# A change to a kernel

A Trainium2 kernel in Tile for eight cores. Each change is traced through the code before it is run; then its result is given, and at the end why.

## The inputs

From the reference program:

~~~python
kernel_name = 'mk_flamingo_gated_d1_seqx_r8_37eb9a'
~~~

The reference program's inputs, by name, type and shape, before any split over the cores:

~~~text
x: bfloat16 [8, 100, 128]
ctx_512: bfloat16 [8, 1444, 64]
g_xattn: bfloat16 [1]
g_ffn: bfloat16 [1]
L0_xattn_Wq: bfloat16 [128, 1024]
L0_xattn_Wk: bfloat16 [64, 1024]
L0_xattn_Wv: bfloat16 [64, 1024]
L0_xattn_Wo: bfloat16 [1024, 128]
L0_xattn_bo: bfloat16 [128]
L0_ffn_w_gate: bfloat16 [352, 128]
L0_ffn_w_up: bfloat16 [352, 128]
L0_ffn_w_down: bfloat16 [128, 352]
~~~

## The kernel

This version passes the check below.

~~~python
import math
from concourse import bass, mybir
from concourse.masks import make_identity
F32 = mybir.dt.float32
BF16 = mybir.dt.bfloat16
F16 = mybir.dt.float16
I32 = mybir.dt.int32
ALU = mybir.AluOpType
ACT = mybir.ActivationFunctionType
AX = mybir.AxisListType
ET = mybir.EngineType
NB, N, D = 8, 100, 128
M, C = 1444, 64
MT, MR = 11, 36
IF = 352
IS = IF // 8
ALL = ("core_a", "core_b", "hbm")
def input_shard_spec():
    return {
        "x": (ALL, None, None),
        "ctx_512": (ALL, None, None),
        "L0_ffn_w_gate": (ALL, None),
        "L0_ffn_w_up": (ALL, None),
    }
def b3(ap):
    return ap.rearrange("p (b k) -> p b k", k=16)
def kernel(tc, ins, outs):
    nc = tc.nc
    out = outs[0]
    x, ctx = ins["x"], ins["ctx_512"]
    V, S, G, T = nc.vector, nc.scalar, nc.gpsimd, nc.tensor
    with (
        tc.sbuf_pool(name="cst", bufs=1) as cp,
        tc.sbuf_pool(name="wrk", bufs=2) as wp,
        tc.psum_pool(name="ps", bufs=1) as pp,
        tc.manual_schedule(engines={ET.PE, ET.DVE, ET.Activation, ET.Pool, ET.SP}),
    ):
        def sb(shape, dt, name):
            return cp.tile(shape, dt, name=name)
        def ms(shape, dt, name):
            return pp.tile(shape, dt, name=name, tag="ms", bufs=2)
        x_sb = sb([N, D], BF16, "x_sb")
        ctx_c = sb([128, MT, C], BF16, "ctx_c")
        wq = sb([128, 1024], BF16, "wq")
        wk = sb([64, 1024], BF16, "wk")
        wv = sb([64, 1024], BF16, "wv")
        wo = sb([128, 8, D], BF16, "wo")
        tl = sb([128, C + 1], BF16, "tl")
        wgu = sb([2 * IS, D], BF16, "wgu")
        wd = sb([128, IF], BF16, "wd")
        gb = sb([128, 2], BF16, "gb")
        bo = sb([N, D], BF16, "bo")
        warm = sb([128, 512], BF16, "warm")
        wkTz = sb([128, 8, 2, 2, C], BF16, "wkTz")
        wv_bd = sb([128, 8, 128], BF16, "wv_bd")
        ctxT = sb([128, 7, 128], BF16, "ctxT")
        ctxa = sb([128, MT, C + 1], BF16, "ctxa")
        NAT = 6
        ats = [sb([128, 832], BF16, f"at{k}") for k in range(NAT)]
        cst = sb([128, 3], F32, "cst")
        nc.sync.dma_start(out=x_sb[:], in_=x[0])
        S.dma_start(out=wq[:, 0:256], in_=ins["L0_xattn_Wq"][:, 0:256])
        S.preload_act_table_set("natural_log_exp_and_others")
        nc.sync.dma_start(out=wk[:, 0:256], in_=ins["L0_xattn_Wk"][:, 0:256])
        nc.sync.dma_start(out=ctx_c[:], in_=ctx[0, 0 : 128 * MT, :].rearrange("(p t) c -> p t c", t=MT))
        V.memset(warm[:], 0.0)
        V.memset(wkTz[:, 0:2], 0.0)
        V.memset(tl[:], 0.0)
        V.memset(tl[0:MR, C : C + 1], 1.0)
        V.memset(tl[64 : 64 + MR, C : C + 1], 1.0)
        V.memset(cst[:, 0:1], 1e-5)
        V.memset(cst[:, 1:2], math.log(1e12))
        nc.sync.dma_start(out=tl[0:MR, 0:C], in_=ctx[0, 128 * MT : M, :])
        nc.sync.dma_start(out=tl[64 : 64 + MR, 0:C], in_=ctx[0, 128 * MT : M, :])
        nc.sync.dma_start(out=wk[:, 256:1024], in_=ins["L0_xattn_Wk"][:, 256:1024])
        nc.sync.dma_start(out=wq[:, 256:1024], in_=ins["L0_xattn_Wq"][:, 256:1024])
        ident = sb([128, 128], BF16, "ident")
        make_identity(nc, ident[:])
        ident16 = sb([128, 128], F16, "ident16")
        G.tensor_copy(out=ident16[:], in_=ident[:])
        V.memset(ctxT[64:128, 5:7, :], 0.0)
        V.memset(wkTz[:, 2:8], 0.0)
        G.memset(ctxa[:, :, C : C + 1], 1.0)
        for k in range(NAT):
            G.memset(ats[k][:, 600:832], 0.0)
        G.tensor_copy(out=ctxa[:, :, 0:C], in_=ctx_c[:])
        nc.sync.dma_start(out=wv[:], in_=ins["L0_xattn_Wv"][:, :])
        nc.sync.dma_start(out=wo[:], in_=ins["L0_xattn_Wo"].rearrange("(p d) e -> d p e", d=128))
        nc.sync.dma_start(out=wd[:], in_=ins["L0_ffn_w_down"][:, :])
        nc.sync.dma_start(out=wgu[0:IS], in_=ins["L0_ffn_w_gate"][:, :])
        nc.sync.dma_start(out=wgu[IS : 2 * IS], in_=ins["L0_ffn_w_up"][:, :])
        G.dma_start(out=gb[:, 0:1], in_=ins["g_xattn"][:].partition_broadcast(128))
        G.dma_start(out=gb[:, 1:2], in_=ins["g_ffn"][:].partition_broadcast(128))
        G.dma_start(out=bo[:], in_=ins["L0_xattn_bo"][:].partition_broadcast(N))
        G.memset(wv_bd[:], 0.0)
        wps = pp.tile([128, 512], F32, name="wps", tag="sc", bufs=2)
        for _ in range(6):
            T.matmul(wps[:], warm[:, 0:128], warm[:], start=True, stop=True)
        def ln_stats(srcs, name):
            k = len(srcs)
            sts = wp.tile([N, 6 * k], F32, name=name + "_st")
            for j, a in enumerate(srcs):
                V.bn_stats(out=sts[:, 6 * j : 6 * j + 6], in_=a)
            mv = wp.tile([N, 2], F32, name=name + "_mv")
            V.bn_aggr(out=mv[:], in_=sts[:])
            ln = wp.tile([N, 1], F32, name=name + "_ln")
            S.activation(out=ln[:], in_=mv[:, 1:2], func=ACT.Ln, bias=cst[0:N, 0:1])
            return mv, ln
        qt = sb([128, 4, 400], F16, "qt")
        xlT = sb([128, N], F16, "xlT")
        st = {}
        vcopy, scopy = V.tensor_copy, S.copy
        mv1, ln1 = ln_stats([x_sb[:]], "l1")
        rstd1 = wp.tile([N, 1], F32, name="rstd1")
        S.activation(out=rstd1[:], in_=ln1[:], func=ACT.Exp, scale=-0.5)
        def wk_tr(p0, p1):
            t = ms([128, 8, C], BF16, "wktp")
            for p in range(p0, p1):
                T.transpose(t[:, p - p0, :], wk[:, 128 * p : 128 * p + 128], ident[0:64, 0:64])
            st["wkt"] = t
        def wk_ev(p0, p1, r, cpy):
            n = p1 - p0
            sl = slice(64 * r, 64 * r + 64)
            cpy(out=wkTz[sl, p0:p1, r], in_=st["wkt"][sl, 0:n, :].unsqueeze(2).to_broadcast([64, n, 2, C]))
        wk_tr(0, 2)
        wk_ev(0, 2, 0, scopy)
        wk_ev(0, 2, 1, scopy)
        xl = sb([N, D], F16, "xl")
        V.tensor_scalar(out=xl[:], in0=x_sb[:], scalar1=mv1[:, 0:1], scalar2=rstd1[:], op0=ALU.subtract, op1=ALU.mult)
        def fill(n):
            for _ in range(n):
                T.matmul(wps[:, 0:128], warm[:, 0:128], warm[:, 0:128], start=True, stop=True)
        fill(3)
        cpp = pp.tile([128, 5, 128], BF16, name="cpp", tag="sc", bufs=2)
        def ctx_tr(g0, g1):
            for g in range(g0, g1):
                T.transpose(cpp[:, g, :], ctx_c[:, 2 * g : 2 * g + 2, :].rearrange("p t c -> p (t c)"), ident[:])
        xlT_p = pp.tile([128, N], F16, name="xlT_p", tag="pv1", bufs=1)
        T.transpose(xlT_p[:], xl[:], ident16[0:N, 0:N])
        vcopy(out=xlT[:], in_=xlT_p[:])
        ctx_tr(0, 1)
        fill(2)
        scopy(out=ctxT[:, 0:1, :], in_=cpp[:, 0:1, :])
        qT0 = sb([128, 2, N], F16, "qT0")
        q0p = [pp.tile([128, N], F32, name=f"q0p{j}", tag=f"pv{j}", bufs=1) for j in range(2)]
        for j in range(2):
            T.matmul(q0p[j][:], wq[:, 128 * j : 128 * j + 128], xlT[:], start=True, stop=True)
            (vcopy, scopy)[j](out=qT0[:, j], in_=q0p[j][:])
        ctx_tr(1, 5)
        qp0 = [ms([128, 2, N], F32, f"qp0{j}") for j in range(2)]
        for j in range(2):
            for r in range(2):
                T.matmul(
                    qp0[j][:, r, :], wkTz[:, j, r].rearrange("p two c -> p (two c)"), qT0[:, j], start=True, stop=True
                )
            (vcopy, scopy)[j](out=qt[:, 0, 200 * j : 200 * j + 200], in_=qp0[j][:].rearrange("p h n -> p (h n)"))
        def ctx_rest():
            c2 = pp.tile([128, 2, 128], BF16, name="c2", tag="pv0", bufs=1)
            T.transpose(c2[0:64, 0, :], ctx_c[:, 10, :], ident[:])
            T.transpose(c2[0:64, 1, 0:MR], tl[0:MR, 0:C], ident[0:MR, 0:MR])
            vcopy(out=ctxT[:, 1:5, :], in_=cpp[:, 1:5, :])
            vcopy(out=ctxT[0:64, 5, :], in_=c2[0:64, 0, :])
            vcopy(out=ctxT[64:128, 5, 0:MR], in_=c2[0:64, 1, 0:MR])
            vcopy(out=ctxT[64:128, 6, 64 : 64 + MR], in_=c2[0:64, 1, 0:MR])
        ctx_rest()
        fill(4)
        def q_mm(q):
            t = ms([128, 2, N], F32, "qmp")
            for j in range(2):
                T.matmul(t[:, j, :], wq[:, 256 * q + 128 * j : 256 * q + 128 * j + 128], xlT[:], start=True, stop=True)
            st["qmp"] = t
        def q_ev(q):
            qT = wp.tile([128, 2, N], F16, name="qT")
            vcopy(out=qT[:], in_=st["qmp"][:])
            st["qT"] = qT
        def qt_mm(q):
            t = ms([128, 4, N], F32, "qtp")
            for h in range(4):
                T.matmul(
                    t[:, h, :], wkTz[:, 2 * q + h // 2, h % 2].rearrange("p two c -> p (two c)"), st["qT"][:, h // 2, :],
                    start=True, stop=True,
                )
            st["qtp"] = t
        def qt_ev(q):
            vcopy(out=qt[:, q, :], in_=st["qtp"][:].rearrange("p h n -> p (h n)"))
        NG = 6
        def score(i):
            q, g = divmod(i, NG)
            sc = pp.tile([128, 1024], F32, name="sc", tag="sc", bufs=2)
            T.matmul(sc[:, 112:512], ctxT[0:64, g, :], qt[0:64, q, :], start=True, stop=True)
            if g < 5:
                w = 400
                T.matmul(sc[:, 512:912], ctxT[64:128, g, :], qt[64:128, q, :], start=True, stop=True)
            else:
                w = 200
                T.matmul(sc[:, 512:712], ctxT[64:128, 5, :], qt[64:128, q, 0:200], start=True, stop=False)
                T.matmul(sc[:, 512:712], ctxT[64:128, 6, :], qt[64:128, q, 200:400], start=False, stop=True)
            S.activation(out=ats[i % NAT][:, 0 : 400 + w], in_=sc[:, 112 : 512 + w], func=ACT.Exp, scale=0.125)
        pv = {}
        def pvmm(i):
            q, g = divmod(i, NG)
            at = ats[i % NAT]
            if g == 0:
                pv[q] = [pp.tile([128, 4, C + 1], F32, name=f"pv{r}", tag=f"pv{r}", bufs=1) for r in range(2)]
            for u in range(2):
                t = 2 * g + u
                for h in range(4):
                    for r in range(2):
                        sl = slice(64 * r, 64 * r + 64)
                        if t < MT:
                            o = u * 400 + h * N
                            rhs = ctxa[sl, t, :]
                        else:
                            if h // 2 != r:
                                continue
                            o = 400 + (h % 2) * N
                            rhs = tl[sl, :]
                        T.matmul(
                            pv[q][r][:, h, :], at[sl, o : o + 128], rhs, start=t == 0 and h == 0, stop=t >= MT - 1,
                            skip_group_check=True,
                        )
        xacc = [sb([N, D + 1], F32, f"xacc{k}") for k in range(5)]
        wvo = sb([128, 8, D + 1], F16, "wvo")
        tg = sb([128, 2], F32, "tg")
        def fin_a(q, eng=None):
            sB = wp.tile([N, 4, C + 1], F32, name="sB")
            vcopy(out=sB[:], in_=pv[q][1][0:N])
            s = wp.tile([N, 4, C + 1], F32, name="s")
            V.tensor_tensor(out=s[:], in0=pv[q][0][0:N], in1=sB[:], op=ALU.add)
            rec = wp.tile([N, 4, 1], F32, name="rec")
            V.reciprocal(out=rec[:], in_=s[:, :, C : C + 1])
            on = wp.tile([N, 4, C], F16, name="on")
            (eng or G).tensor_tensor(out=on[:], in0=s[:, :, 0:C], in1=rec[:].to_broadcast([N, 4, C]), op=ALU.mult)
            st["on"] = on
        def fin_b(q):
            otp = ms([128, 2, N], F16, "otp")
            for j in range(2):
                T.transpose(otp[:, j, :], st["on"][:, 2 * j : 2 * j + 2].rearrange("p h c -> p (h c)"), ident16[0:N, 0:N])
            st["otp"] = otp
        def fin_be(q):
            ot = wp.tile([128, 2, N], F16, name="ot")
            vcopy(out=ot[:], in_=st["otp"][:])
            st["ot"] = ot
        def fin_c(q):
            acc = ms([N, D + 1], F32, "acc")
            for j in range(2):
                T.matmul(acc[:], st["ot"][:, j, :], wvo[:, 2 * q + j, :], start=j == 0, stop=j == 1)
            st["acc"] = acc
        def fin_ce(q):
            V.scalar_tensor_tensor(
                out=xacc[q + 1][:], in0=st["acc"][:], scalar=tg[0:N, 0:1], in1=xacc[q][:], op0=ALU.mult, op1=ALU.add
            )
        def dummy(n):
            t = pp.tile([128, 512], F32, name="dum", tag="sc", bufs=2)
            for _ in range(n):
                T.matmul(t[:], warm[:, 0:128], warm[:], start=True, stop=True)
        def fin_last():
            p0, p1 = pv[3]
            sB, s_, rec, on, ot = [], [], [], [], []
            otp = ms([128, 2, N], F16, "otp")
            acc = ms([N, D + 1], F32, "acc")
            for j in range(2):
                hs = slice(2 * j, 2 * j + 2)
                sB.append(wp.tile([N, 2, C + 1], F32, name=f"lsB{j}"))
                scopy(out=sB[j][:], in_=p1[0:N, hs])
            for j in range(2):
                hs = slice(2 * j, 2 * j + 2)
                s_.append(wp.tile([N, 2, C + 1], F32, name=f"ls{j}"))
                V.tensor_tensor(out=s_[j][:], in0=p0[0:N, hs], in1=sB[j][:], op=ALU.add)
            for j in range(2):
                rec.append(wp.tile([N, 2, 1], F32, name=f"lrec{j}"))
                V.reciprocal(out=rec[j][:], in_=s_[j][:, :, C : C + 1])
            for j in range(2):
                on.append(wp.tile([N, 2, C], F16, name=f"lon{j}"))
                V.tensor_tensor(out=on[j][:], in0=s_[j][:, :, 0:C], in1=rec[j][:].to_broadcast([N, 2, C]), op=ALU.mult)
            dummy(4)
            for j in range(2):
                T.transpose(otp[:, j, :], on[j][:].rearrange("p h c -> p (h c)"), ident16[0:N, 0:N])
            for j in range(2):
                ot.append(wp.tile([128, N], F16, name=f"lot{j}"))
                (scopy, vcopy)[j](out=ot[j][:], in_=otp[:, j, :])
                T.matmul(acc[:], ot[j][:], wvo[:, 6 + j, :], start=j == 0, stop=j == 1)
            for o in (slice(0, 64), slice(64, D + 1)):
                V.scalar_tensor_tensor(
                    out=xacc[4][:, o], in0=acc[:, o], scalar=tg[0:N, 0:1], in1=xacc[3][:, o], op0=ALU.mult, op1=ALU.add
                )
        def wv_tr():
            t = ms([128, 8, C], BF16, "wvtp")
            for p in range(8):
                T.transpose(t[:, p, :], wv[:, 128 * p : 128 * p + 128], ident[0:64, 0:64])
            st["wvt"] = t
        def wv_ev(r):
            sl = slice(64 * r, 64 * r + 64)
            vcopy(out=wv_bd[sl, :, C * r : C * r + C], in_=st["wvt"][sl])
        def wvo_mm(hf):
            t = ms([128, 4, D], F32, "wvp")
            for k in range(4):
                T.matmul(t[:, k, :], wv_bd[:, 4 * hf + k, :], wo[:, 4 * hf + k, :], start=True, stop=True)
            st["wvp"] = t
        def wvo_ev(hf):
            hs = slice(4 * hf, 4 * hf + 4)
            sm = wp.tile([128, 4, 1], F32, name="sm")
            V.tensor_reduce(out=sm[:, :, 0], in_=st["wvp"][:], axis=AX.X, op=ALU.add)
            V.scalar_tensor_tensor(
                out=wvo[:, hs, 0:D], in0=sm[:].to_broadcast([128, 4, D]), scalar=-1.0 / D, in1=st["wvp"][:],
                op0=ALU.mult, op1=ALU.add,
            )
            V.tensor_scalar(out=wvo[:, hs, D : D + 1], in0=sm[:], scalar1=1.0 / D, scalar2=None, op0=ALU.mult)
        def gates():
            e2, e3, e4 = (sb([128, 2], F32, f"e{k}") for k in (2, 3, 4))
            yield S.activation(out=e2[:], in_=gb[:], func=ACT.Exp, scale=2.0)
            yield V.tensor_scalar(out=e3[:], in0=e2[:], scalar1=1.0, scalar2=None, op0=ALU.add)
            yield V.reciprocal(out=e4[:], in_=e3[:])
            yield V.tensor_scalar(out=tg[:], in0=e4[:], scalar1=-2.0, scalar2=1.0, op0=ALU.mult, op1=ALU.add)
            xb = sb([N, D], F32, "xb")
            yield V.scalar_tensor_tensor(out=xb[:], in0=bo[:], scalar=tg[0:N, 0:1], in1=x_sb[:], op0=ALU.mult, op1=ALU.add)
            sx = sb([N, 6], F32, "sx")
            yield V.bn_stats(out=sx[:], in_=xb[:])
            mx = sb([N, 2], F32, "mx")
            yield V.bn_aggr(out=mx[:], in_=sx[:])
            G.tensor_copy(out=xacc[0][:, D : D + 1], in_=mx[:, 0:1])
            yield G.tensor_scalar(out=xacc[0][:, 0:D], in0=xb[:], scalar1=mx[:, 0:1], scalar2=None, op0=ALU.subtract)
        def e2m1(ex, v):
            return V.tensor_scalar(out=ex, in0=v.bitcast(I32), scalar1=0x7F800000, scalar2=None, op0=ALU.bitwise_and)
        def magic(mg, ex):
            return V.tensor_scalar(out=mg, in0=ex.bitcast(F32), scalar1=96.0, scalar2=96.0, op0=ALU.mult, op1=ALU.max)
        def wquant(src, rows, nblk, dst, nm):
            w = nblk * 16
            am, sc, rs, rt = (sb([128, nblk], F32, nm + k) for k in ("am", "sc", "rs", "rt"))
            xn = sb([128, w], F32, nm + "xn")
            ex = sb([128, w], I32, nm + "ex")
            mg, t, qq = (sb([128, w], BF16, nm + k) for k in ("_mg", "_t", "_qq"))
            R = slice(0, rows)
            yield V.tensor_reduce(out=am[R], in_=b3(src), axis=AX.X, op=ALU.max, apply_absolute_value=True)
            yield V.tensor_scalar(out=sc[R], in0=am[R], scalar1=1.0 / 6.0, scalar2=1e-12, op0=ALU.mult, op1=ALU.max)
            yield V.reciprocal(out=rs[R], in_=sc[R])
            yield V.tensor_scalar(out=rt[R], in0=rs[R], scalar1=1.0 - 2.0**-15, scalar2=None, op0=ALU.mult)
            yield G.tensor_tensor(out=b3(xn[R]), in0=b3(src), in1=rt[R].unsqueeze(2).to_broadcast([rows, nblk, 16]), op=ALU.mult)
            yield e2m1(ex[R], xn[R])
            yield magic(mg[R], ex[R])
            yield V.tensor_tensor(out=t[R], in0=xn[R], in1=mg[R], op=ALU.add)
            yield V.tensor_tensor(out=qq[R], in0=t[R], in1=mg[R], op=ALU.subtract)
            yield G.tensor_tensor(out=b3(dst), in0=b3(qq[R]), in1=sc[R].unsqueeze(2).to_broadcast([rows, nblk, 16]), op=ALU.mult)
        wguq = sb([2 * IS, D], F16, "wguq")
        wdq = sb([128, IF], BF16, "wdq")
        wguT = sb([128, 2 * IS], F16, "wguT")
        wall = sb([128, NB, 2 * IS], F16, "wall")
        wdT = sb([128, 4, D], BF16, "wdT")
        qg = wquant(wgu[:], 2 * IS, 8, wguq[:], "wg")
        qd = wquant(wd[:], 128, 22, wdq[:], "wd")
        CH = [(0, 96), (96, 80), (176, 96), (272, 80)]
        def wgu_tr():
            t = ms([128, 2 * IS], F16, "wgtp")
            T.transpose(t[:], wguq[:], ident16[0 : 2 * IS, 0 : 2 * IS])
            st["wgt"] = t
        def wgu_ev():
            vcopy(out=wguT[:], in_=st["wgt"][:])
        def wd_tr():
            t = ms([128, 4, D], BF16, "wdtp")
            for k, (o, w) in enumerate(CH):
                T.transpose(t[0:w, k, :], wdq[:, o : o + w], ident[:])
            st["wdt"] = t
        def wd_ev():
            t = st["wdt"]
            vcopy(out=wdT[0:96, 0:4:2], in_=t[0:96, 0:4:2])
            vcopy(out=wdT[0:80, 1:4:2], in_=t[0:80, 1:4:2])
        mine = sb([N, D], BF16, "mine")
        every = sb([N, NB, D], BF16, "every")
        with tc.collective(replica_groups=[list(range(8))], shared_outs=[wall[:], every[:]], sems=2) as cc:
            s_w, s_o = cc.sems
            inc = {}
            def wsend():
                inc["w"] = cc.remote_dma_broadcast_einops(wall[:], wguT[:], remote_sem=s_w, repeat="R p f -> S p R f")
                cc.wait_inc(s_w, inc["w"], acquire=[wall[:]])
            pre, post = {}, {}
            gt = gates()
            nx = lambda *gs: [lambda g=g: next(g) for g in gs]
            def at_pre(i, *fs):
                pre.setdefault(i, []).extend(fs)
            def at_post(i, *fs):
                post.setdefault(i, []).extend(fs)
            at_post(0, lambda: wk_tr(2, 8))
            at_pre(1, lambda: wk_ev(2, 8, 0, vcopy))
            at_post(1, lambda: q_mm(1))
            at_pre(2, lambda: q_ev(1), lambda: wk_ev(2, 8, 1, vcopy))
            at_pre(3, *nx(qg, gt))
            at_post(3, lambda: qt_mm(1), lambda: q_mm(2))
            at_pre(4, lambda: qt_ev(1), lambda: q_ev(2), *nx(qg, gt))
            at_pre(5, *nx(qg, gt, qd))
            at_post(5, wv_tr)
            at_pre(6, lambda: wv_ev(0), lambda: wv_ev(1), *nx(qg, qg, gt))
            at_post(6, lambda: qt_mm(2), lambda: q_mm(3))
            at_pre(7, lambda: qt_ev(2), lambda: q_ev(3), *nx(qd))
            at_pre(8, lambda: fin_a(0), *nx(qd, gt))
            at_pre(9, *nx(qg, qd, qd, gt, qg))
            at_post(9, lambda: qt_mm(3), lambda: wvo_mm(0))
            at_pre(10, lambda: qt_ev(3), *nx(qg, gt, qg, qg, gt))
            at_pre(11, lambda: wvo_ev(0))
            at_post(11, lambda: fin_b(0), lambda: wvo_mm(1))
            at_pre(12, lambda: fin_be(0), *nx(qd, qd))
            at_pre(13, lambda: wvo_ev(1))
            at_post(13, lambda: fin_c(0), wgu_tr)
            at_pre(14, wgu_ev, wsend, lambda: fin_ce(0), lambda: fin_a(1))
            at_pre(15, *nx(qd, qd))
            at_pre(16, *nx(qd))
            at_post(17, lambda: fin_b(1), wd_tr)
            at_pre(18, lambda: fin_be(1), wd_ev)
            at_post(18, lambda: fin_c(1))
            at_pre(19, lambda: fin_ce(1))
            at_pre(20, lambda: fin_a(2, V))
            at_post(21, lambda: fin_b(2))
            at_pre(22, lambda: fin_be(2))
            at_post(22, lambda: fin_c(2))
            at_pre(23, lambda: fin_ce(2))
            pend = []
            NI = 4 * NG
            for i in range(NI):
                score(i)
                pend.append(i)
                for f in pre.get(i, []):
                    f()
                n = 0
                while pend and n < 2:
                    lag = 3 if pend[0] % NG == 0 and pend[0] else 2
                    if i < pend[0] + lag:
                        break
                    pvmm(pend.pop(0))
                    n += 1
                for f in post.get(i, []):
                    f()
            for k in pend:
                pvmm(k)
            fin_last()
            xc = xacc[4]
            H2 = [slice(0, 64), slice(64, 128)]
            sq = sb([N, D], F32, "sq")
            ss = sb([N, 1], F32, "ss")
            S.activation(out=sq[:], in_=xc[:, 0:D], func=ACT.Square, accum_out=ss[:])
            ln2, r12, rstd2 = (sb([N, 1], F32, k) for k in ("ln2", "r12", "rstd2"))
            S.activation(out=ln2[:], in_=ss[:], func=ACT.Ln, scale=1.0 / D, bias=cst[0:N, 0:1])
            S.activation(out=r12[:], in_=ln2[:], func=ACT.Exp, scale=-0.5, bias=cst[0:N, 1:2])
            S.activation(out=rstd2[:], in_=ln2[:], func=ACT.Exp, scale=-0.5)
            S.preload_act_table_set("silu_and_others")
            x1 = sb([N, D], F32, "x1")
            G.tensor_scalar(out=x1[:], in0=xc[:, 0:D], scalar1=xc[:, D : D + 1], scalar2=None, op0=ALU.add)
            class Q:
                def __init__(z, src, dst, nblk, nm):
                    w = nblk * 16
                    z.src, z.dst = src, dst
                    z.am, z.sc, z.rs, z.s2 = (sb([N, nblk], F32, nm + k) for k in ("am", "sc", "rs", "s2"))
                    z.xn = sb([N, w], F32, nm + "xn")
                    z.ex = sb([N, w], I32, nm + "ex")
                    z.mg, z.t, z.q = (sb([N, w], BF16, nm + k) for k in ("_mg", "_t", "_qq"))
                    z.bc = lambda a: a.unsqueeze(2).to_broadcast([N, nblk, 16])
                    z.dsc = z.sc
                def red(z):
                    V.tensor_reduce(out=z.am[:], in_=b3(z.src), axis=AX.X, op=ALU.max, apply_absolute_value=True)
                def scl(z, clamp):
                    V.tensor_scalar(out=z.sc[:], in0=z.am[:], scalar1=1.0 / 6.0, scalar2=clamp, op0=ALU.mult, op1=ALU.max)
                def rcp(z):
                    V.reciprocal(out=z.rs[:], in_=z.sc[:])
                def rsc(z, r):
                    V.tensor_scalar(out=z.s2[:], in0=z.sc[:], scalar1=r, scalar2=None, op0=ALU.mult)
                    z.dsc = z.s2
                def nrm(z, e=V):
                    e.tensor_tensor(out=b3(z.xn[:]), in0=b3(z.src), in1=z.bc(z.rs[:]), op=ALU.mult)
                def exp2(z):
                    e2m1(z.ex[:], z.xn[:])
                def mag(z):
                    magic(z.mg[:], z.ex[:])
                def r1(z):
                    V.tensor_tensor(out=z.t[:], in0=z.xn[:], in1=z.mg[:], op=ALU.add)
                def r2(z):
                    V.tensor_tensor(out=z.q[:], in0=z.t[:], in1=z.mg[:], op=ALU.subtract)
                def out(z):
                    V.tensor_tensor(out=b3(z.dst), in0=b3(z.q[:]), in1=z.bc(z.dsc[:]), op=ALU.mult)
            xq = sb([N, D], F16, "xq")
            xam, x6, xrs, xs2 = (sb([N, 8], F32, f"x{k}") for k in ("am", "six", "rs", "s2"))
            qs = [Q(xc[:, o], xq[:, o], 4, f"xq{k}") for k, o in enumerate(H2)]
            for k, z in enumerate(qs):
                b = slice(4 * k, 4 * k + 4)
                z.am, z.rs, z.dsc = xam[:, b], xrs[:, b], xs2[:, b]
                z.red()
            V.tensor_scalar(out=x6[:], in0=xam[:], scalar1=1.0 / 6.0, scalar2=1e-30, op0=ALU.mult, op1=ALU.max)
            V.reciprocal(out=xrs[:], in_=x6[:])
            for z in qs:
                V.scalar_tensor_tensor(
                    out=b3(z.xn[:]), in0=z.bc(z.rs[:]), scalar=r12[:], in1=b3(z.src), op0=ALU.min, op1=ALU.mult
                )
            for z in qs:
                z.exp2()
            V.tensor_scalar(out=xs2[:], in0=x6[:], scalar1=rstd2[:], scalar2=1e-12, op0=ALU.mult, op1=ALU.max)
            for step in (Q.mag, Q.r1, Q.r2, Q.out):
                for z in qs:
                    step(z)
            dummy(9)
            xqp = ms([128, N], F16, "xqp")
            T.transpose(xqp[:], xq[:], ident16[0:N, 0:N])
            xqT = sb([128, N], F16, "xqT")
            vcopy(out=xqT[:], in_=xqp[:])
            hq = sb([N, IF], BF16, "hq")
            hT = sb([128, 4, N], BF16, "hT")
            hh = sb([N, IF], F32, "hh")
            sg = sb([N, IF], F32, "sg")
            up1 = sb([N, 176], F32, "up1")
            wgv = wall[:, :, 0:IS]
            wuv = wall[:, :, IS : 2 * IS]
            def rcols(v, k):
                return v[:, 4 * k : 4 * k + 4, :]
            gpa = [pp.tile([N, 4, IS], F32, name=f"gp{k}", tag=f"pv{k}", bufs=1) for k in range(2)]
            upa = [ms([N, 4, IS], F32, f"up{k}") for k in range(2)]
            fl = lambda a: a[:].rearrange("p r j -> p (r j)")
            for k in range(2):
                T.matmul(gpa[k][:], xqT[:], rcols(wgv, k), start=True, stop=True)
            for k in range(2):
                T.matmul(upa[k][:], xqT[:], rcols(wuv, k), start=True, stop=True)
            HV = [slice(0, 176), slice(176, 352)]
            for k, o in enumerate(HV):
                S.activation(out=sg[:, o], in_=fl(gpa[k]), func=ACT.Silu)
            scopy(out=up1[:], in_=fl(upa[1]))
            G.tensor_tensor(out=hh[:, HV[1]], in0=sg[:, HV[1]], in1=up1[:], op=ALU.mult)
            V.tensor_tensor(out=hh[:, HV[0]], in0=sg[:, HV[0]], in1=fl(upa[0]), op=ALU.mult)
            a, b = [Q(hh[:, o], hq[:, o], 11, f"h{k}") for k, o in enumerate(HV)]
            a.red(); a.scl(1e-12); a.rcp(); a.nrm()
            b.red(); b.scl(1e-12); b.rcp(); b.nrm(G)
            a.exp2(); a.mag(); a.r1(); b.exp2(); a.r2(); b.mag(); a.out(); b.r1(); b.r2(); b.out()
            dummy(10)
            hp = [pp.tile([128, 2, N], BF16, name=f"hp{k}", tag=f"pv{k}", bufs=1) for k in range(2)]
            for k, (o, w) in enumerate(CH):
                T.transpose(hp[k // 2][0:w, k % 2, :], hq[:, o : o + w], ident[0:N, 0:N])
            for k in range(2):
                cpy = (scopy, vcopy)[k]
                cpy(out=hT[0:96, 2 * k], in_=hp[k][0:96, 0])
                cpy(out=hT[0:80, 2 * k + 1], in_=hp[k][0:80, 1])
            dp = ms([N, D], F32, "dp")
            for k, (o, w) in enumerate(CH):
                T.matmul(dp[:], hT[0:w, k, :], wdT[0:w, k, :], start=k == 0, stop=k == 3)
            V.scalar_tensor_tensor(out=mine[:], in0=dp[:], scalar=tg[0:N, 1:2], in1=x1[:], op0=ALU.mult, op1=ALU.add)
            inc["o"] = cc.remote_dma_broadcast_einops(every[:], mine[:], remote_sem=s_o, repeat="R p f -> S p R f")
            cc.wait_inc(s_o, inc["o"], acquire=[every[:]])
        nc.sync.dma_start(out=out.rearrange("r p f -> p r f"), in_=every[:])
~~~

## The check

Each version is built for the chip and then run in the instruction-level simulator with its race detector on. The run must end, and the outputs must be finite and agree with the reference within bounds. A version can fail by a data race, a semaphore race, a deadlock, NaN or inf, wrong values, a read of memory that it has not written, or a refusal by the build. The simulator fills memory that was never written with NaN and refuses most reads of bytes that still belong to an earlier tile. Tile gives a tile its slot at its first write; tiles of one tag take their slots in the order in which the code first writes them, while other ready work may be reordered; a deadlock over slots is found when the kernel is built.

## Change 1, to the kernel above

~~~diff
--- before.py
+++ after.py
@@ -14,6 +14,13 @@
 MT, MR = 11, 36
 IF = 352
 IS = IF // 8
+NG_W = 2 * IS + 32
+KA = 128
+KB = IF // 2 - KA
+O_LO, O_G = D + 1, 2 * D + 2
+O_A = O_G + 2 * IS
+O_B = O_A + 32
+PAY = O_B + 32
 ALL = ("core_a", "core_b", "hbm")
 def input_shard_spec():
     return {
@@ -21,6 +28,9 @@
         "ctx_512": (ALL, None, None),
         "L0_ffn_w_gate": (ALL, None),
         "L0_ffn_w_up": (ALL, None),
+        "L0_ffn_w_down": (ALL, None),
+        "L0_xattn_Wv": (None, ALL),
+        "L0_xattn_Wo": (ALL, None),
     }
 def b3(ap):
     return ap.rearrange("p (b k) -> p b k", k=16)
@@ -43,16 +53,15 @@
         ctx_c = sb([128, MT, C], BF16, "ctx_c")
         wq = sb([128, 1024], BF16, "wq")
         wk = sb([64, 1024], BF16, "wk")
-        wv = sb([64, 1024], BF16, "wv")
-        wo = sb([128, 8, D], BF16, "wo")
+        wv = sb([64, 128], BF16, "wv")
+        wo = sb([128, D], BF16, "wo")
         tl = sb([128, C + 1], BF16, "tl")
-        wgu = sb([2 * IS, D], BF16, "wgu")
-        wd = sb([128, IF], BF16, "wd")
+        wgd = sb([NG_W, IF // 2], BF16, "wgd")
         gb = sb([128, 2], BF16, "gb")
         bo = sb([N, D], BF16, "bo")
         warm = sb([128, 512], BF16, "warm")
         wkTz = sb([128, 8, 2, 2, C], BF16, "wkTz")
-        wv_bd = sb([128, 8, 128], BF16, "wv_bd")
+        wv_bd = sb([128, 128], BF16, "wv_bd")
         ctxT = sb([128, 7, 128], BF16, "ctxT")
         ctxa = sb([128, MT, C + 1], BF16, "ctxa")
         NAT = 6
@@ -66,6 +75,7 @@
         V.memset(warm[:], 0.0)
         V.memset(wkTz[:, 0:2], 0.0)
         V.memset(tl[:], 0.0)
+        V.memset(wgd[:, D:], 0.0)
         V.memset(tl[0:MR, C : C + 1], 1.0)
         V.memset(tl[64 : 64 + MR, C : C + 1], 1.0)
         V.memset(cst[:, 0:1], 1e-5)
@@ -84,11 +94,11 @@
         for k in range(NAT):
             G.memset(ats[k][:, 600:832], 0.0)
         G.tensor_copy(out=ctxa[:, :, 0:C], in_=ctx_c[:])
+        nc.sync.dma_start(out=wgd[0:IS, 0:D], in_=ins["L0_ffn_w_gate"][:, :])
+        nc.sync.dma_start(out=wgd[IS : 2 * IS, 0:D], in_=ins["L0_ffn_w_up"][:, :])
+        nc.sync.dma_start(out=wgd[2 * IS : NG_W, :], in_=ins["L0_ffn_w_down"].rearrange("r (t k) -> (r t) k", t=2))
         nc.sync.dma_start(out=wv[:], in_=ins["L0_xattn_Wv"][:, :])
-        nc.sync.dma_start(out=wo[:], in_=ins["L0_xattn_Wo"].rearrange("(p d) e -> d p e", d=128))
-        nc.sync.dma_start(out=wd[:], in_=ins["L0_ffn_w_down"][:, :])
-        nc.sync.dma_start(out=wgu[0:IS], in_=ins["L0_ffn_w_gate"][:, :])
-        nc.sync.dma_start(out=wgu[IS : 2 * IS], in_=ins["L0_ffn_w_up"][:, :])
+        nc.sync.dma_start(out=wo[:], in_=ins["L0_xattn_Wo"][:, :])
         G.dma_start(out=gb[:, 0:1], in_=ins["g_xattn"][:].partition_broadcast(128))
         G.dma_start(out=gb[:, 1:2], in_=ins["g_ffn"][:].partition_broadcast(128))
         G.dma_start(out=bo[:], in_=ins["L0_xattn_bo"][:].partition_broadcast(N))
@@ -130,7 +140,7 @@
         def fill(n):
             for _ in range(n):
                 T.matmul(wps[:, 0:128], warm[:, 0:128], warm[:, 0:128], start=True, stop=True)
-        fill(3)
+        fill(2)
         cpp = pp.tile([128, 5, 128], BF16, name="cpp", tag="sc", bufs=2)
         def ctx_tr(g0, g1):
             for g in range(g0, g1):
@@ -146,7 +156,7 @@
         for j in range(2):
             T.matmul(q0p[j][:], wq[:, 128 * j : 128 * j + 128], xlT[:], start=True, stop=True)
             (vcopy, scopy)[j](out=qT0[:, j], in_=q0p[j][:])
-        ctx_tr(1, 5)
+        ctx_tr(1, 4)
         qp0 = [ms([128, 2, N], F32, f"qp0{j}") for j in range(2)]
         for j in range(2):
             for r in range(2):
@@ -155,6 +165,7 @@
                 )
             (vcopy, scopy)[j](out=qt[:, 0, 200 * j : 200 * j + 200], in_=qp0[j][:].rearrange("p h n -> p (h n)"))
         def ctx_rest():
+            ctx_tr(4, 5)
             c2 = pp.tile([128, 2, 128], BF16, name="c2", tag="pv0", bufs=1)
             T.transpose(c2[0:64, 0, :], ctx_c[:, 10, :], ident[:])
             T.transpose(c2[0:64, 1, 0:MR], tl[0:MR, 0:C], ident[0:MR, 0:MR])
@@ -163,7 +174,7 @@
             vcopy(out=ctxT[64:128, 5, 0:MR], in_=c2[0:64, 1, 0:MR])
             vcopy(out=ctxT[64:128, 6, 64 : 64 + MR], in_=c2[0:64, 1, 0:MR])
         ctx_rest()
-        fill(4)
+        fill(2)
         def q_mm(q):
             t = ms([128, 2, N], F32, "qmp")
             for j in range(2):
@@ -219,8 +230,7 @@
                             pv[q][r][:, h, :], at[sl, o : o + 128], rhs, start=t == 0 and h == 0, stop=t >= MT - 1,
                             skip_group_check=True,
                         )
-        xacc = [sb([N, D + 1], F32, f"xacc{k}") for k in range(5)]
-        wvo = sb([128, 8, D + 1], F16, "wvo")
+        xacc = [sb([N, D + 1], F32, f"xacc{k}") for k in range(2)]
         tg = sb([128, 2], F32, "tg")
         def fin_a(q, eng=None):
             sB = wp.tile([N, 4, C + 1], F32, name="sB")
@@ -231,25 +241,27 @@
             V.reciprocal(out=rec[:], in_=s[:, :, C : C + 1])
             on = wp.tile([N, 4, C], F16, name="on")
             (eng or G).tensor_tensor(out=on[:], in0=s[:, :, 0:C], in1=rec[:].to_broadcast([N, 4, C]), op=ALU.mult)
-            st["on"] = on
+            st["on", q] = on
         def fin_b(q):
             otp = ms([128, 2, N], F16, "otp")
             for j in range(2):
-                T.transpose(otp[:, j, :], st["on"][:, 2 * j : 2 * j + 2].rearrange("p h c -> p (h c)"), ident16[0:N, 0:N])
+                T.transpose(otp[:, j, :], st["on", q][:, 2 * j : 2 * j + 2].rearrange("p h c -> p (h c)"), ident16[0:N, 0:N])
             st["otp"] = otp
         def fin_be(q):
-            ot = wp.tile([128, 2, N], F16, name="ot")
+            ot = sb([128, 2, N], F16, f"ot{q}")
             vcopy(out=ot[:], in_=st["otp"][:])
-            st["ot"] = ot
+            st["ot", q] = ot
+        def acc_mm(p, ot):
+            for k, o in enumerate((0, O_LO)):
+                T.matmul(
+                    st["acc"][:], ot, wall[:, p, o : o + D + 1], start=p == 0 and k == 0, stop=p == 7 and k == 1,
+                    skip_group_check=True,
+                )
         def fin_c(q):
-            acc = ms([N, D + 1], F32, "acc")
-            for j in range(2):
-                T.matmul(acc[:], st["ot"][:, j, :], wvo[:, 2 * q + j, :], start=j == 0, stop=j == 1)
-            st["acc"] = acc
-        def fin_ce(q):
-            V.scalar_tensor_tensor(
-                out=xacc[q + 1][:], in0=st["acc"][:], scalar=tg[0:N, 0:1], in1=xacc[q][:], op0=ALU.mult, op1=ALU.add
-            )
+            if q == 0:
+                st["acc"] = ms([N, D + 1], F32, "acc")
+            for j in range(2):
+                acc_mm(2 * q + j, st["ot", q][:, j, :])
         def dummy(n):
             t = pp.tile([128, 512], F32, name="dum", tag="sc", bufs=2)
             for _ in range(n):
@@ -257,8 +269,8 @@
         def fin_last():
             p0, p1 = pv[3]
             sB, s_, rec, on, ot = [], [], [], [], []
-            otp = ms([128, 2, N], F16, "otp")
-            acc = ms([N, D + 1], F32, "acc")
+            otp = [ms([128, N], F16, "otl"), pp.tile([128, N], F16, name="otl1", tag="sc", bufs=2)]
+            acc = st["acc"]
             for j in range(2):
                 hs = slice(2 * j, 2 * j + 2)
                 sB.append(wp.tile([N, 2, C + 1], F32, name=f"lsB{j}"))
@@ -275,37 +287,37 @@
                 V.tensor_tensor(out=on[j][:], in0=s_[j][:, :, 0:C], in1=rec[j][:].to_broadcast([N, 2, C]), op=ALU.mult)
             dummy(4)
             for j in range(2):
-                T.transpose(otp[:, j, :], on[j][:].rearrange("p h c -> p (h c)"), ident16[0:N, 0:N])
+                T.transpose(otp[j][:], on[j][:].rearrange("p h c -> p (h c)"), ident16[0:N, 0:N])
             for j in range(2):
                 ot.append(wp.tile([128, N], F16, name=f"lot{j}"))
-                (scopy, vcopy)[j](out=ot[j][:], in_=otp[:, j, :])
-                T.matmul(acc[:], ot[j][:], wvo[:, 6 + j, :], start=j == 0, stop=j == 1)
+                (scopy, vcopy)[j](out=ot[j][:], in_=otp[j][:])
+                acc_mm(6 + j, ot[j][:])
             for o in (slice(0, 64), slice(64, D + 1)):
                 V.scalar_tensor_tensor(
-                    out=xacc[4][:, o], in0=acc[:, o], scalar=tg[0:N, 0:1], in1=xacc[3][:, o], op0=ALU.mult, op1=ALU.add
+                    out=xacc[1][:, o], in0=acc[:, o], scalar=tg[0:N, 0:1], in1=xacc[0][:, o], op0=ALU.mult, op1=ALU.add
                 )
+        pay = sb([128, PAY], F16, "pay")
+        wall = sb([128, NB, PAY], F16, "wall")
         def wv_tr():
-            t = ms([128, 8, C], BF16, "wvtp")
-            for p in range(8):
-                T.transpose(t[:, p, :], wv[:, 128 * p : 128 * p + 128], ident[0:64, 0:64])
+            t = ms([128, C], BF16, "wvtp")
+            T.transpose(t[:], wv[:], ident[0:64, 0:64])
             st["wvt"] = t
-        def wv_ev(r):
-            sl = slice(64 * r, 64 * r + 64)
-            vcopy(out=wv_bd[sl, :, C * r : C * r + C], in_=st["wvt"][sl])
-        def wvo_mm(hf):
-            t = ms([128, 4, D], F32, "wvp")
-            for k in range(4):
-                T.matmul(t[:, k, :], wv_bd[:, 4 * hf + k, :], wo[:, 4 * hf + k, :], start=True, stop=True)
+        def wv_ev():
+            for r in range(2):
+                sl = slice(64 * r, 64 * r + 64)
+                vcopy(out=wv_bd[sl, C * r : C * r + C], in_=st["wvt"][sl])
+        def wvo_mm():
+            t = ms([128, D], F32, "wvp")
+            T.matmul(t[:], wv_bd[:], wo[:], start=True, stop=True)
             st["wvp"] = t
-        def wvo_ev(hf):
-            hs = slice(4 * hf, 4 * hf + 4)
-            sm = wp.tile([128, 4, 1], F32, name="sm")
-            V.tensor_reduce(out=sm[:, :, 0], in_=st["wvp"][:], axis=AX.X, op=ALU.add)
-            V.scalar_tensor_tensor(
-                out=wvo[:, hs, 0:D], in0=sm[:].to_broadcast([128, 4, D]), scalar=-1.0 / D, in1=st["wvp"][:],
-                op0=ALU.mult, op1=ALU.add,
-            )
-            V.tensor_scalar(out=wvo[:, hs, D : D + 1], in0=sm[:], scalar1=1.0 / D, scalar2=None, op0=ALU.mult)
+        def wvo_ev():
+            sm = sb([128, 1], F32, "sm")
+            V.tensor_reduce(out=sm[:], in_=st["wvp"][:], axis=AX.X, op=ALU.add)
+            wf = sb([128, D + 1], F32, "wf")
+            V.tensor_scalar(out=wf[:, D : D + 1], in0=sm[:], scalar1=1.0 / D, scalar2=None, op0=ALU.mult)
+            V.tensor_scalar(out=wf[:, 0:D], in0=st["wvp"][:], scalar1=wf[:, D : D + 1], scalar2=None, op0=ALU.subtract)
+            G.tensor_copy(out=pay[:, 0 : D + 1], in_=wf[:])
+            G.tensor_tensor(out=pay[:, O_LO : O_LO + D + 1], in0=wf[:], in1=pay[:, 0 : D + 1], op=ALU.subtract)
         def gates():
             e2, e3, e4 = (sb([128, 2], F32, f"e{k}") for k in (2, 3, 4))
             yield S.activation(out=e2[:], in_=gb[:], func=ACT.Exp, scale=2.0)
@@ -341,36 +353,25 @@
             yield V.tensor_tensor(out=t[R], in0=xn[R], in1=mg[R], op=ALU.add)
             yield V.tensor_tensor(out=qq[R], in0=t[R], in1=mg[R], op=ALU.subtract)
             yield G.tensor_tensor(out=b3(dst), in0=b3(qq[R]), in1=sc[R].unsqueeze(2).to_broadcast([rows, nblk, 16]), op=ALU.mult)
-        wguq = sb([2 * IS, D], F16, "wguq")
-        wdq = sb([128, IF], BF16, "wdq")
-        wguT = sb([128, 2 * IS], F16, "wguT")
-        wall = sb([128, NB, 2 * IS], F16, "wall")
-        wdT = sb([128, 4, D], BF16, "wdT")
-        qg = wquant(wgu[:], 2 * IS, 8, wguq[:], "wg")
-        qd = wquant(wd[:], 128, 22, wdq[:], "wd")
-        CH = [(0, 96), (96, 80), (176, 96), (272, 80)]
-        def wgu_tr():
-            t = ms([128, 2 * IS], F16, "wgtp")
-            T.transpose(t[:], wguq[:], ident16[0 : 2 * IS, 0 : 2 * IS])
-            st["wgt"] = t
-        def wgu_ev():
-            vcopy(out=wguT[:], in_=st["wgt"][:])
-        def wd_tr():
-            t = ms([128, 4, D], BF16, "wdtp")
-            for k, (o, w) in enumerate(CH):
-                T.transpose(t[0:w, k, :], wdq[:, o : o + w], ident[:])
-            st["wdt"] = t
-        def wd_ev():
-            t = st["wdt"]
-            vcopy(out=wdT[0:96, 0:4:2], in_=t[0:96, 0:4:2])
-            vcopy(out=wdT[0:80, 1:4:2], in_=t[0:80, 1:4:2])
+        wq4 = sb([128, IF // 2], F16, "wq4")
+        qg = wquant(wgd[:], NG_W, 11, wq4[0:NG_W], "wg")
+        CH = [(0, KA), (KA, KB), (KA + KB, KA), (2 * KA + KB, KB)]
+        def wgd_tr():
+            t = ms([128, NG_W], F16, "wgta")
+            T.transpose(t[:], wq4[0:NG_W, 0:KA], ident16[0:NG_W, 0:NG_W])
+            t2 = ms([KB, NG_W], F16, "wgtb")
+            T.transpose(t2[:], wq4[0:NG_W, KA : KA + KB], ident16[0:NG_W, 0:NG_W])
+            st["wgt"] = t, t2
+        def wgd_ev():
+            vcopy(out=pay[:, O_G : O_G + NG_W], in_=st["wgt"][0][:])
+            vcopy(out=pay[0:KB, O_B : O_B + 32], in_=st["wgt"][1][:, 2 * IS : NG_W])
         mine = sb([N, D], BF16, "mine")
         every = sb([N, NB, D], BF16, "every")
         with tc.collective(replica_groups=[list(range(8))], shared_outs=[wall[:], every[:]], sems=2) as cc:
             s_w, s_o = cc.sems
             inc = {}
             def wsend():
-                inc["w"] = cc.remote_dma_broadcast_einops(wall[:], wguT[:], remote_sem=s_w, repeat="R p f -> S p R f")
+                inc["w"] = cc.remote_dma_broadcast_einops(wall[:], pay[:], remote_sem=s_w, repeat="R p f -> S p R f")
                 cc.wait_inc(s_w, inc["w"], acquire=[wall[:]])
             pre, post = {}, {}
             gt = gates()
@@ -386,32 +387,28 @@
             at_pre(3, *nx(qg, gt))
             at_post(3, lambda: qt_mm(1), lambda: q_mm(2))
             at_pre(4, lambda: qt_ev(1), lambda: q_ev(2), *nx(qg, gt))
-            at_pre(5, *nx(qg, gt, qd))
+            at_pre(5, *nx(qg, gt))
             at_post(5, wv_tr)
-            at_pre(6, lambda: wv_ev(0), lambda: wv_ev(1), *nx(qg, qg, gt))
+            at_pre(6, wv_ev, *nx(qg, qg, gt))
             at_post(6, lambda: qt_mm(2), lambda: q_mm(3))
-            at_pre(7, lambda: qt_ev(2), lambda: q_ev(3), *nx(qd))
-            at_pre(8, lambda: fin_a(0), *nx(qd, gt))
-            at_pre(9, *nx(qg, qd, qd, gt, qg))
-            at_post(9, lambda: qt_mm(3), lambda: wvo_mm(0))
-            at_pre(10, lambda: qt_ev(3), *nx(qg, gt, qg, qg, gt))
-            at_pre(11, lambda: wvo_ev(0))
-            at_post(11, lambda: fin_b(0), lambda: wvo_mm(1))
-            at_pre(12, lambda: fin_be(0), *nx(qd, qd))
-            at_pre(13, lambda: wvo_ev(1))
-            at_post(13, lambda: fin_c(0), wgu_tr)
-            at_pre(14, wgu_ev, wsend, lambda: fin_ce(0), lambda: fin_a(1))
-            at_pre(15, *nx(qd, qd))
-            at_pre(16, *nx(qd))
-            at_post(17, lambda: fin_b(1), wd_tr)
-            at_pre(18, lambda: fin_be(1), wd_ev)
-            at_post(18, lambda: fin_c(1))
-            at_pre(19, lambda: fin_ce(1))
+            at_pre(7, lambda: qt_ev(2), lambda: q_ev(3), *nx(gt))
+            at_pre(8, lambda: fin_a(0), *nx(qg, gt))
+            at_pre(9, *nx(qg, gt, qg))
+            at_post(9, lambda: qt_mm(3), wvo_mm)
+            at_pre(10, lambda: qt_ev(3), *nx(qg, gt, qg))
+            at_pre(11, wvo_ev)
+            at_post(11, lambda: fin_b(0))
+            at_pre(12, lambda: fin_be(0))
+            at_post(13, wgd_tr)
+            at_pre(14, wgd_ev, wsend, lambda: fin_a(1))
+            at_post(17, lambda: fin_b(1))
+            at_pre(18, lambda: fin_be(1))
+            at_post(19, lambda: fin_c(0))
             at_pre(20, lambda: fin_a(2, V))
+            at_post(20, lambda: fin_c(1))
             at_post(21, lambda: fin_b(2))
             at_pre(22, lambda: fin_be(2))
             at_post(22, lambda: fin_c(2))
-            at_pre(23, lambda: fin_ce(2))
             pend = []
             NI = 4 * NG
             for i in range(NI):
@@ -431,7 +428,7 @@
             for k in pend:
                 pvmm(k)
             fin_last()
-            xc = xacc[4]
+            xc = xacc[1]
             H2 = [slice(0, 64), slice(64, 128)]
             sq = sb([N, D], F32, "sq")
             ss = sb([N, 1], F32, "ss")
@@ -503,8 +500,8 @@
             hh = sb([N, IF], F32, "hh")
             sg = sb([N, IF], F32, "sg")
             up1 = sb([N, 176], F32, "up1")
-            wgv = wall[:, :, 0:IS]
-            wuv = wall[:, :, IS : 2 * IS]
+            wgv = wall[:, :, O_G : O_G + IS]
+            wuv = wall[:, :, O_G + IS : O_A]
             def rcols(v, k):
                 return v[:, 4 * k : 4 * k + 4, :]
             gpa = [pp.tile([N, 4, IS], F32, name=f"gp{k}", tag=f"pv{k}", bufs=1) for k in range(2)]
@@ -530,12 +527,14 @@
                 T.transpose(hp[k // 2][0:w, k % 2, :], hq[:, o : o + w], ident[0:N, 0:N])
             for k in range(2):
                 cpy = (scopy, vcopy)[k]
-                cpy(out=hT[0:96, 2 * k], in_=hp[k][0:96, 0])
-                cpy(out=hT[0:80, 2 * k + 1], in_=hp[k][0:80, 1])
-            dp = ms([N, D], F32, "dp")
+                cpy(out=hT[0:KA, 2 * k], in_=hp[k][0:KA, 0])
+                cpy(out=hT[0:KB, 2 * k + 1], in_=hp[k][0:KB, 1])
+            dp = ms([N, NB, 16], F32, "dp")
             for k, (o, w) in enumerate(CH):
-                T.matmul(dp[:], hT[0:w, k, :], wdT[0:w, k, :], start=k == 0, stop=k == 3)
-            V.scalar_tensor_tensor(out=mine[:], in0=dp[:], scalar=tg[0:N, 1:2], in1=x1[:], op0=ALU.mult, op1=ALU.add)
+                ob = (O_A, O_B)[k % 2]
+                wdv = wall[0:w, :, ob : ob + 32].rearrange("p r (d t) -> p r d t", t=2)[:, :, :, k // 2]
+                T.matmul(dp[:], hT[0:w, k, :], wdv, start=k == 0, stop=k == 3)
+            V.scalar_tensor_tensor(out=mine[:], in0=dp[:].rearrange("p r d -> p (r d)"), scalar=tg[0:N, 1:2], in1=x1[:], op0=ALU.mult, op1=ALU.add)
             inc["o"] = cc.remote_dma_broadcast_einops(every[:], mine[:], remote_sem=s_o, repeat="R p f -> S p R f")
             cc.wait_inc(s_o, inc["o"], acquire=[every[:]])
         nc.sync.dma_start(out=out.rearrange("r p f -> p r f"), in_=every[:])
~~~

### Trace

1. The diff in order:
- Constants: NG_W=120, KA=128, KB=48, O_LO=129, O_G=258, O_A=346, O_B=378, PAY=410.
- Shard spec: `w_down`, `Wv` and `Wo` become per-core shards.
- Tiles: `wv`, `wo` and `wv_bd` shrink; `wgu` and `wd` merge into `wgd` [120,176], with a memset and new loads.
- Warm-up: `fill` counts fall; transpose 4 of `cpp` moves into `ctx_rest`.
- Attention tail: `xacc` has two tiles; `on` and `ot` are kept per q; one `acc` (tag `ms`) spans all q; the last transposes use `ms` and `sc`.
- `pay` and `wall` [128,8,410] replace `wvo`, `wguT` and `wdT`; `wvo_ev` and `wgd_ev` write `pay`.
- One `wquant` of 120 rows; two transposes in `wgd_tr`.
- `wsend` sends `pay[:]`; the schedule table is edited.
- Down projection: `hT` slices, `dp` and `wdv` change.

2. Loads. The down shard is 16 rows of 352, viewed as 32 rows of 176, and fills `wgd[88:120]`. Gate and up fill rows 0:88, columns 0:128. Are columns 128:176 of those rows defined? `V.memset(wgd[:, D:], 0.0)` writes them before the down DMA, and Tile orders that overlapping write. A zero block gives `am`=0, `sc`=1e-12, `rs`=1e12 and `xn`=0, all finite.

3. Generators. `wquant` has ten yields. The `qg` calls are 1, 1, 1, 2, 1, 2, 2 at slots 3, 4, 5, 6, 8, 9, 10, ten in all, so `wq4[0:120]` is complete before `wgd_tr` at post 13. `gates` has eight yields, taken once each at slots 3 to 10. Both are exhausted, with no StopIteration.

4. Warm-up. Does `ctx_tr(4, 5)` write `cpp` too late? It is the first line of `ctx_rest`, ahead of the copy `cpp[:, 1:5, :]`, and Tile tracks that read. `score(0)` comes after both.

5. Wv·Wo. `wvtp` [128,64] is the transpose of one [64,128] shard. The two copies fill the diagonal blocks of `wv_bd`; `G.memset(wv_bd[:], 0.0)` gives the rest. `wf[:, D]` holds sum/128 and `wf[:, 0:D]` subtracts it from PSUM on VectorE. The two GpSimd operations read SBUF only. They store a high and a low half at columns 0:129 and 129:258. A half precision product against high plus low keeps the value.

6. PSUM `ms`, two slots. Could `acc`, held from post 19 to the end of `fin_last`, starve the tag? `wgta` and `wgtb` take both slots at post 13 and `wgd_ev` frees them at 14. `otp`(1) is written at 17 and read at 18. `acc` is first written at 19, q=0. `otp`(2) takes the other slot at 21, `fin_be(2)` frees it at 22, and `otl` uses it next. Slots come from a free pool, so `otl` need not wait for `acc`. The other last transpose uses `sc`. `xqp` comes after the final read of `acc`.

7. Accumulation in `acc`. `start` holds only at p=0, k=0 and `stop` only at p=7, k=1. Trips are p=0,1 at post 19, p=2,3 at 20, p=4,5 at 22 and p=6,7 in `fin_last`. The Trainium skill's PSUM page says `first_mm` clears bits over the whole bank and quadrants written; 129 fp32 are 516 bytes of one bank, and no other group shares it. The sum stays intact. `ot{q}` tiles are separate, and `on` has two buffers with each tile consumed before the third is made.

8. Wall arrival. `fin_c(0)` at post 19 reads `wall` after `wsend` at pre 14, whose `wait_inc` acquires it. The send on each core depends on no remote data, so no cycle between cores appears.

9. Down projection. For odd k, w=48 and `wdv = wall[0:48, :, 378:410]`; for even k, w=128 and columns 346:378. The `(d t)` split with t=k//2 matches the load's `(r t)`. Output order r, d gives 8×16=128 columns. `CH` is (0,128), (128,48), (176,128), (304,48), matching the `hT` copies. A bf16 stationary with an f16 moving operand is also the pairing of `ctxT` and `qt`; the operands are two-byte floats.

10. Who writes every byte of `pay` before the send? The writers are:
- `pay[:, 0 : D + 1]`: columns 0:129, all partitions.
- `pay[:, O_LO : O_LO + D + 1]`: columns 129:258, all partitions.
- `pay[:, O_G : O_G + NG_W]`: columns 258:378, all partitions.
- `pay[0:KB, O_B : O_B + 32]`: columns 378:410, partitions 0:48 only.

Partitions 48:128 of columns 378:410 have no writer: 80 partitions × 64 bytes. No memset names `pay`.

11. Is that region read? `remote_dma_broadcast_einops(wall[:], pay[:], ...)` reads the entire tile, all 128 partitions and 410 columns. The bytes are still the never-written fill, NaN. Later matmuls take only `wall[0:48, ..., 378:410]`, so the fill does not enter the arithmetic and outputs would stay finite. The read by the send itself remains. The base kernel's corresponding source, `wguT[:]`, was written whole by `wgu_ev`.

12. Other operands. `wall` costs 8×820=6560 bytes per partition against 1408 before, offset by the removed weights. `dummy(4)` and `otl1` share tag `sc` in code order, and `dum` has no later reader.

13. Forecast: schedule, slots, indices and accumulation close. The fault met first, on every schedule, is the send of `pay[:]` at slot 14 over 80 partitions of unwritten columns 378:410. It is a read of unwritten memory. The remaining doubt is whether a copy whose fill nobody consumes is tolerated.

Verdict before the run: it reads memory that it has not written, or goes out of bounds (chance of passing: 32 in 100).

### Result

The version read memory that it had not written, or went out of bounds.

~~~text
concourse.bass_interp.WorkerFailure: Worker process crashed during simulation: 1 (exit code 1), 3 (exit code 1), 5 (exit code 1), 8 (exit code 1)
Worker 1 raised RuntimeError: Attempt to read data for sbuf tensor pay_235 (id: 41) accessed memory that's partially uninitialized
(The other workers' errors are in this exception's `raised`, and on stderr.)
~~~

## Trying a fix

Steps 10 and 11 found this fault: the message's `pay_235` is the tile `pay`, whose partitions 48:128 of columns 378:410 have no writer before `wsend` reads `pay[:]`. A fill of columns 378:410 ahead of `wgd_ev` has to supply them.

~~~diff
--- before.py
+++ after.py
@@ -298,4 +298,5 @@
                 )
         pay = sb([128, PAY], F16, "pay")
+        G.memset(pay[:, O_B:PAY], 0.0)
         wall = sb([128, NB, PAY], F16, "wall")
         def wv_tr():
~~~

The memset writes 128 partitions by 32 columns, and the three other writers cover columns 0:378, so the send finds all 410 columns written. `wgd_ev` overwrites partitions 0:48 later, and Tile orders that overlap. Starting at partition 0 avoids an odd start at 48. No tile or byte is added. The doubt left is a second fault hidden behind the send, in the long `acc` accumulation, the strided `wdv` operand or the value bounds. Chance of passing: 88 in 100.

The patched version passed the check.

The run confirms that `pay` was the only cause the check had left to report: with the memset the version passes, though the patched version was not run on a chip. The patch cures the fault by giving the send defined bytes. It gives up nothing of the change and adds one Pool write that the second copy of `wgd_ev` must follow. The same memset placed inside `wgd_ev`, before that copy, is another possible place.

## Why change 1 failed

The deciding rule is the check's own: a read of unwritten memory by a send such as this one fails, whether or not a later instruction uses the bytes. Before the change, one copy filled the whole source tile of the send, so the send could not reach beyond what was written.

On a chip the unwritten bytes would travel as stale data into `wall[48:128, :, 378:410]`. The only reader of those columns takes `wall[0:w, ...]` with w = 48, so by the code no result would depend on them.

The trace in hindsight. The forecast was right, and steps 10 and 11 decided it: the list of writers, set against a send of the full tile. The doubt in step 13, whether unconsumed fill is tolerated in a copy, is settled: the read itself is refused.

The patched version passes with the same `ms` lines as the failing one, so the slot order that step 6 worked out brings no deadlock there. Steps 3, 7 and 9 hold on a recount: ten `qg` yields, eight `gates` yields, 129 × 4 = 516 bytes, and 8 × 16 = 128 output columns.

To carry over. When several results are packed into one tile that is then sent whole by a send such as this one, list each writer's partitions as well as its columns; a block written on fewer partitions than the send reads leaves unwritten bytes unless another write before the send covers the rest, and the check refuses the read even if no later computation uses them.
